# A change to a kernel

A Trainium2 kernel in raw Bass. Each change is traced through the code before it is run; then its result is given, and at the end why.

## The inputs

From the reference program:

~~~python
kernel_name = 'mk_gnn_preln_d4_gnn_r16_a83d61'
~~~

The reference program's inputs, by name, type and shape:

~~~text
x: float32 [3125, 128]
src: int32 [50000]
dst: int32 [50000]
edge_weight: float32 [50000]
L0_gnn_W0: float32 [128, 64]
L0_gnn_b0: float32 [64]
L0_gnn_W1: float32 [128, 64]
L0_gnn_b1: float32 [64]
L0_gnn_fc0: float32 [64, 1]
L0_gnn_bf0: float32 [1]
L0_gnn_fc1: float32 [64, 1]
L0_gnn_bf1: float32 [1]
L1_gnn_W_lin: float32 [128, 128]
L1_gnn_b_lin: float32 [128]
L1_gnn_W_att: float32 [256, 4]
L1_gnn_b_att: float32 [4]
L2_gnn_Wq1: float32 [128, 512]
L2_gnn_bq1: float32 [512]
L2_gnn_Wk1: float32 [128, 512]
L2_gnn_bk1: float32 [512]
L2_gnn_Wv1: float32 [128, 512]
L2_gnn_bv1: float32 [512]
L2_gnn_Ws1: float32 [128, 512]
L2_gnn_bs1: float32 [512]
L2_gnn_Wq2: float32 [512, 256]
L2_gnn_bq2: float32 [256]
L2_gnn_Wk2: float32 [512, 256]
L2_gnn_bk2: float32 [256]
L2_gnn_Wv2: float32 [512, 256]
L2_gnn_bv2: float32 [256]
L2_gnn_Ws2: float32 [512, 128]
L2_gnn_bs2: float32 [128]
L3_gnn_ln_gamma: float32 [128]
L3_gnn_ln_beta: float32 [128]
L3_gnn_W: float32 [128, 256]
L3_gnn_b: float32 [128]
~~~

## The kernel

This version passes the check below. Parts that the changes do not touch are left out, as marked.

~~~python
import concourse.bass as bass
from concourse import mybir
from contextlib import ExitStack
class Steps:
    def __init__(self, eng, sem, i, per, first=0):
        self.eng, self.sem, self.start, self.per, self.n = eng, sem, i * per + first, per, 0
    def did(self, ins):
        self.n += 1
        ins.then_inc(self.sem, 1)
    def link(self, ins):
        self.did(ins)
        self.eng.wait_ge(self.sem, self.start + self.n)
    def end(self):
        assert self.n == self.per, (self.n, self.per)
def gnn_stack(nc, a, out):
# ... lines 16 to 19 left out
    P, F = 128, 128
    N, E = x_in.shape[0], src_in.shape[0]
    NB = -(-N // P)
# ... lines 23 to 34 left out
    T = G * U
    TQ = T // 4
# ... lines 37 to 41 left out
    NG = J // HU
# ... lines 43 to 47 left out
    XH = -(-NB * (PER - 1) // HU)
    NX = XH * HU
    assert 0 < EP <= P and P * JM + EP * HU == E and CH * CB == NB and NG % NS == 0 and NG % 2 == 0 and G * U >= (E + NB * (P - 1)) // P
    ctx = ExitStack()
    with ctx:
# ... lines 53 to 86 left out
        def view(base, at, shape, dt=f32):
# ... lines 88 to 99 left out
        def carve(at, shape, dt=f32):
            return view(work, at, shape, dt)
        accf = acc[:, :, :].rearrange("p a b -> p (a b)")
# ... lines 103 to 106 left out
        ring512 = [carve(0, [2 * HU, 512]), view(accf, 0, [2 * HU, 512])]
# ... lines 108 to 116 left out
        rel_x = carve(10240, [NX])
        alpha_x = carve(10240 + NX, [NX, 4])
        window_f = carve(10240 + 5 * NX, [NX])
        window_x = carve(10240 + 6 * NX, [NX], i32)
        tile_x = carve(10240 + 7 * NX, [NX], i32)
        rel_half = carve(10240 + 8 * NX, [2, HU])
        strips_of = carve(10240 + 8 * NX + 2 * HU, [T // 2], i32)
        strips_x = carve(10240 + 8 * NX + 2 * HU + T // 2, [NX // 2], i32)
# ... lines 125 to 140 left out
        earlier = carve(7296, [2, HU * P], bf16)
# ... lines 142 to 176 left out
        pre = accf[:, 0:1 + NB * J]
# ... lines 178 to 180 left out
        fill = [accf[:, f0:f0 + TP * RW[0]], accf[:, f0 + TP * RW[0]:f0 + TP * (RW[0] + RW[1])]]
# ... lines 182 to 188 left out
        XR = 4 * P
        MASKS = 3076
        def masks(n):
            base, at = (accf, 0) if n < 2 else (bigf, 3 * NP)
            return (base[0:TQ, at:at + XR + 1], base[0:TQ, at + 514:at + 515 + XR],
                    *(base[0:TQ, at + 1028 + 512 * c:at + 1540 + 512 * c] for c in range(4)))
        tot = view(accf, 3076, [4, XR])
        pw = view(accf, 5124, [4, XR])
        run = view(accf, 7172, [4, XR])
        keyR = accf[:, 9220:9220 + XR]
        keyS = accf[:, 9732:9732 + T]
        rows = accf[:, 10148:10148 + 12 * (TQ + 1)].rearrange("p (n r) -> p n r", n=12)
        padk = accf[:, 11408:11408 + T]
        shown = carve(0, [XR, 8])
# ... lines 203 to 207 left out
        h_all, hn_all, msg_all = (accf[:, n * NP:(n + 1) * NP].rearrange("p (b f) -> p b f", f=F) for n in range(3))
        bst = view(accf, 3 * NP, [NB, 6])
        mean_var = view(accf, 3 * NP + 160, [NB, 2])
        dev, inv, shift = (accf[:, 3 * NP + 224 + 32 * n:3 * NP + 224 + 32 * n + NB] for n in range(3))
        st = sb("st", [P, 64])
        ps = ctx.enter_context(nc.psum_tensor("ps", [P, 8, 512], f32))
# ... lines 214 to 225 left out
        rest = view(accf, 12000, [NB, 4])
# ... lines 227 to 233 left out
        hT_all = accf[:, NP:2 * NP]
# ... lines 235 to 238 left out
        picks = view(bigf, 0, [4, NX])
        extra_no = view(bigf, 4 * NX, [NX])
        passed = view(bigf, 5 * NX, [4, NX])
        window_of = blk[0]
        ohw = [carve(4480, [HU * P]), carve(5504, [HU * P]), view(bigf, 0, [HU * P]), view(bigf, 22 * P * 4, [HU * P])]
        by_window = accf.rearrange("p (c j) -> p c j", j=WN)
        extras_from, extras_to, window_less_extra = (accf[:, 11408 + 416 * n:11408 + 416 * n + T] for n in range(3))
        assert T <= 416 and NX <= 128
# ... lines 247 to 286 left out
        s_gate = sem("gate")
# ... lines 288 to 312 left out
        def ph(name):
            if name not in made:
                made[name] = sem(name)
            return made[name]
# ... lines 317 to 319 left out
        SHARED = {"L0h1": "sum", "L0h2": "sum", "L3": "sum", "L2A": "dot", "L2D": "dot"}
        HALVES = G * S4
        RING = {"L0h2": 0, "L1C": HALVES, "L2A": 2 * HALVES, "L2C": 3 * HALVES, "L2D": 4 * HALVES + XH, "L2F": 5 * HALVES + XH}
        CLOSED = {"L0h1": 1, "L0h2": 2, "L1C": 3, "L2F": 4, "L3": 5}
        KEPT = {"L0h1": 1, "L1C": 2, "L2C": 3}
        SCORED = {"L1": 1, "L2A": 2, "L2D": 3}
        BANKS = [range(b, min(b + 4, NB)) for b in range(0, NB, 4)]
        NBK = len(BANKS)
        TURNED = {"n0": 0, "n1": CH + 1, "n2": CH + NBK + 2, "n3": 2 * CH + NBK + 3, "n4": 3 * CH + NBK + 4}
        ROOTS = {"n0": 0, "statistics": CH}
        NORMED = {"n1": 0, "n2": NB, "n3": 2 * NB, "n3b": 3 * NB}
        VARS = {"n1": 0, "n2": 1, "n3": 2, "n3b": 3}
        HT = {"n0": 0, "n1": CH, "n2": CH + NBK, "n3b": 2 * CH + NBK, "n4": 3 * CH + NBK}
        MM = {"n0": 0, "n1": CH + 1, "n3": CH + NBK + 1, "n4": 2 * CH + NBK + 1}
        STORED = {"n0": 0, "n2": CH + 1, "n2b": 2 * CH + 2}
        FILLED = {"n2": 0, "n2b": CH, "n3": 2 * CH}
        ROWS = {"n0": 0, "n2": 16 * CH, "n2b": 32 * CH, "n3": 48 * CH}
        FREE = {"n2": 1, "n2b": 2, "n3": 3}
        ROOTD = float(F) ** -0.5
        SORTED = {"keys_ready": 1, "degrees": 2, "bases": 3, "ends": 4}
# ... lines 340 to 345 stand in the diff
            return EARLIER.get(name, 0) * G * S4 + half_no(i, h)
        def sig(name, what):
            return ph(SHARED.get(name, name) + what)
        def credit(eng, name, what, n):
            if name not in EARLIER:
                eng.sem_inc(sig(name, what), n)
        def gathered(name, i):
            return (rounds[name] * G + i + 1) * HU * 16
        def copied(i, h):
            return (2 * (NG // 2) if h < 2 else 2 * G) * 16 + (i + 1) * 16
        def reloaded(i, h):
            return copied(G - 1, h) + (i + 1) * 16
        def extras_loaded(e):
            return reloaded(G - 1, e % S4) + (e // S4 + 1) * HU * 16
        def values_copied(i, h):
            return reloaded(G - 1, h) + -(-(XH - h) // S4) * HU * 16 + (i + 1) * 16
        def values_reloaded(i, h):
            return values_copied(G - 1, h) + (i + 1) * 16
        def kv_slots(h):
            return ring512[h // 2][:, (h % 2) * HU:(h % 2 + 1) * HU, :]
# ... lines 366 to 390 left out
        def _(sp):
# ... lines 392 to 449 left out
            def rel_rows_out(o):
                sp.wait_ge(s_rele, 2 if o == 0 else 3)
                sp.dma_start(relT_dram[o].rearrange("(q r) e -> r q e", q=4), relTs[0:TQ, :, :]).then_inc(s_relw, 16)
                if o == 0:
                    sp.dma_start(dloT_dram.rearrange("(q r) e -> r q e", q=4), dloTs[0:TQ, :, :]).then_inc(s_relw, 16)
# ... lines 455 to 475 left out
            sp.dma_start(pos_dram.rearrange("(r x) f -> r (x f)", x=XR), shown[0:TQ, :, :].rearrange("p x f -> p (x f)")).then_inc(ph("pos_written"), 16)
# ... lines 477 to 586 left out
        def _(pool):
# ... lines 588 to 602 left out
            def gate(s, n):
                pool.wait_ge(s, n)
                pool.sem_inc(s_gate, 1)
            def scatter(o):
# ... lines 607 to 621 left out
                def group(i, h, nxt, free):
                    gate(s_cp, (o * (NG - 1) + i * NS + h) * 2 + 2)
# ... lines 624 to 636 left out
                for h in range(NS):
                    gate(s_sc[h], (o + 1) * SENT[h] * HU * 16)
                pool.sem_inc(s_scd, 1)
            def gathers(name, o, table, width, landing):
# ... lines 641 to 655 left out
                def half(i, h, nxt, again):
                    gate(ph("indices"), r * G * S4 + half_no(i, h) + 1)
                    if name in RING:
                        gate(ph("ring_free"), RING[name] + half_no(i, h) + 1)
                        if name == "L2A" and not (isinstance(i, int) and i == 0):
                            gate(s_rows[h], copied(i - 1, h))
                        if name == "L2D" and not (isinstance(i, int) and i == 0):
                            gate(s_rows[h], values_copied(i - 1, h))
                        if name == "L2D" and isinstance(i, int) and i == 0 and h >= 2:
                            gate(ph("n2b_evac"), NB + 2 + (h - 1) * HU)
                    elif not (isinstance(i, int) and i == 0):
                        gate(sig(name, "_product"), nth(name, i, h) - S4 + 3)
# ... lines 668 to 679 left out
            gate(s_filled, 32)
            scatter(0)
            gate(s_rec, 16)
            gate(ph("node_rows"), ROWS["n0"] + 16 * CH)
            gate(ph("rows_ready"), 2 * NG)
            gathers("L0h1", 0, t_v0, 128, ring)
            gate(ph("v1_table"), 16)
            gathers("L0h2", 0, t_v1, 65, ring)
            scatter(1)
            gate(ph("pos_written"), 16)
            for b in range(NB):
                nc.gpsimd.indirect_dma_start(
                    node1[:, b, 4:12], None, pos_dram,
                    bass.IndirectOffsetOnAxis(ap=node_pos[:, b:b + 1], axis=0)).then_inc(s_sc[b // CB], 16)
            gate(ph("xl_table"), 16 + 16 * NS)
            gathers("L1C", 1, t_xl, 140, ring140)
            gate(ph("node_rows"), ROWS["n2"] + 16 * CH)
            gathers("L2A", 1, t_h2, F, ring)
            gate(ph("sm_turned"), 5)
            nc.gpsimd.iota(extra_no, [[1, NX]], base=0, channel_multiplier=0, allow_small_or_imprecise_dtypes=True).then_inc(ph("extra_numbers"), 1)
            gate(ph("extra_numbers"), 1)
            gate(ph("tile_cols_kept"), 1)
            for to, c in ((picks, 0), (passed, 1)):
                for q in range(4):
# ... lines 704 to 718 stand in the diff
                return v.unsqueeze(len(v.shape)).to_broadcast(list(v.shape) + [n])
            def one_hots_l2c(m, h, rel, weights, used):
                s = h % 2
                if used:
                    gate(ph("L2C_product"), (m - 4) * HU + HU)
                gate(ph("L2C_plain"), m + 1)
                nc.gpsimd.tensor_tensor(ohw[h].rearrange("p (k h j) -> p k h j", h=4, j=WN),
                                        in_window[:, s, :].rearrange("p (k j) -> p k j", j=WN).unsqueeze(2).to_broadcast([P, HU, 4, WN]),
                                        spread(weights, WN), ALU.mult).then_inc(ph("L2C_onehot"), 1)
            gate(ph("L2C_onehot"), 2)
            for h in (2, 3):
                one_hots_l2c(h, h, rel_w[:, tiles_of(0, h)], alpha[:, tiles_of(0, h), :], False)
            with pool.Fori(1, G) as i:
                for h in range(S4):
                    one_hots_l2c(half_no(i, h), h, rel_w[:, tiles_of(i, h)], alpha[:, tiles_of(i, h), :], True)
            for e in range(XH):
                at = slice(e * HU, (e + 1) * HU)
# ... lines 736 to 741 stand in the diff
        def _(dve):
            V = nc.vector
            flow = Steps(dve, ph("flow"), 0, 0)
            link = flow.link
            def bc(v, n):
                return v.unsqueeze(len(v.shape)).to_broadcast(list(v.shape) + [n])
            link(V.memset(kI, NP))
            link(V.memset(oI, NP))
            link(V.memset(wF, 0.0))
            link(V.memset(fill[0], 0.0))
            link(V.memset(fill[1], 0.0))
            V.memset(bv4[:, :, :], 0.0)
            V.memset(fill[0].rearrange("p (t w) -> p t w", w=RW[0])[:, :, 1], -1.0)
            V.memset(fill[1].rearrange("p (t w) -> p t w", w=RW[1])[:, :, 1], -1.0).then_inc(s_pad, 1)
            V.memset(x[:, NFULL, :], 0.0).then_inc(s_xz, 1)
            link(V.memset(zero_s[:, :], 0.0))
            dve.wait_ge(s_cst, 10)
            link(V.tensor_scalar(flag0, pidx[:, 0:1], float(EP), None, ALU.is_ge))
            link(V.tensor_scalar(padb[:, JM:JE], padb[:, JM:JE], flag0[:, 0:1], None, ALU.mult))
            link(V.tensor_copy(iota_s, iota_f[:, :]))
# ... lines 762 to 869 left out
            def layer_norm(s, xin, root_ready, to=hs):
# ... lines 871 to 877 left out
                s.link(V.reciprocal(st[:, 40:40 + CB], st[:, 32:32 + CB]))
# ... lines 879 to 909 left out
            with dve.Fori(0, CH) as i:
# ... lines 911 to 914 left out
                s.end()
# ... lines 916 to 933 left out
            def encode(hop, agg, dg):
# ... lines 935 to 940 left out
                link(V.reciprocal(r, t))
# ... lines 942 to 957 left out
            def statistics(stage, wait=None):
# ... lines 959 to 969 left out
                link(V.reciprocal(inv, dev))
# ... lines 971 to 1036 left out
            def windows_of_tiles():
                first_key = ps[:, 6, 0:T]
                gap, last = accf[:, 3076:3076 + T], accf[:, 3508:3508 + T]
                keyI, endI = (accf[:, 3940 + 432 * n:3940 + 432 * n + T].bitcast(i32) for n in range(2))
# ... lines 1041 to 1052 left out
            def window_tables():
                link(V.scalar_tensor_tensor(rel_w, window_of[:, :], float(-WN), keyS, ALU.mult, ALU.add))
                dve.wait_ge(ph("extra_rows"), 1)
                link(V.tensor_tensor(window_f, ps[:, 4, NX:2 * NX], extra_no, ALU.add))
                link(V.tensor_scalar(window_f, window_f, float(NWIN - 1), None, ALU.min))
                link(V.scalar_tensor_tensor(rel_x, window_f, float(-WN), ps[:, 4, 0:NX], ALU.mult, ALU.add))
                shifted, shifted_x = extras_from.bitcast(i32), extras_to[0:1, 0:NX].bitcast(i32)
                link(V.tensor_single_scalar(shifted, window_of[:, :], 2, ALU.arith_shift_right))
                link(V.scalar_tensor_tensor(window_of[:, :], shifted, float(3 * PER), window_of[:, :], ALU.mult, ALU.add))
# ... lines 1062 to 1067 left out
                link(V.tensor_copy(tile_x[0:1, :], ps[0:1, 4, 2 * NX:3 * NX]))
                dve.sem_inc(ph("extras_known"), 1)
            def softmax_keys(n, o, H):
                R = TQ
                keep, brk, lead, notlead, trail, nottrail = masks(n)
# ... lines 1073 to 1079 left out
                ky = keyR[0:R, :]
                link(V.tensor_tensor(keep[:, 1:XR], ky[:, 1:XR], ky[:, 0:XR - 1], ALU.is_equal))
                link(V.tensor_scalar(brk, keep, -1.0, BIG, ALU.add, ALU.mult))
                link(V.tensor_scalar(lead, ky, ky[:, 0:1], None, ALU.is_equal))
                link(V.tensor_scalar(notlead, lead, -1.0, BIG, ALU.add, ALU.mult))
                link(V.tensor_scalar(trail, ky, ky[:, XR - 1:XR], None, ALU.is_equal))
                link(V.tensor_scalar(nottrail, trail, -1.0, BIG, ALU.add, ALU.mult))
                (KF, KL, CONT, ONE, A1, B1, AN, BN, CNN) = (rows[0:H, k, :] for k in range(9))
# ... lines 1088 to 1091 left out
                link(V.tensor_tensor(CONT[:, 1:R], KF[:, 1:R], KL[:, 0:R - 1], ALU.is_equal))
                link(V.tensor_tensor(ONE[:, 0:R], KF[:, 0:R], KL[:, 0:R], ALU.is_equal))
                link(V.tensor_tensor(A1[:, 0:R], CONT[:, 0:R], ONE[:, 0:R], ALU.mult))
                link(V.tensor_tensor(B1[:, 0:R], CONT[:, 1:R + 1], ONE[:, 0:R], ALU.mult))
                link(V.tensor_scalar(AN[:, 0:R], A1[:, 0:R], -1.0, BIG, ALU.add, ALU.mult))
                link(V.tensor_scalar(BN[:, 0:R], B1[:, 0:R], -1.0, BIG, ALU.add, ALU.mult))
                link(V.tensor_scalar(CNN, CONT, -1.0, BIG, ALU.add, ALU.mult))
            def softmax(n, H, show):
                R = TQ
                keep, brk, lead, notlead, trail, nottrail = masks(n)
                (CONT, _, A1, B1, AN, BN, CNN, RUN, CR, DR) = (rows[0:H, k, :] for k in range(2, 12))
                dve.sem_inc(ph("sm_scores"), 1)
                back = slice(None, None, -1)
                def spread(h):
                    link(V.tensor_tensor_scan(tot[0:R, h, back], brk[:, 1:XR + 1][:, back], run[0:R, h, back], -BIG, ALU.add, ALU.max))
                for h in range(H):
                    dve.wait_ge(ph("sm_turned"), (0, 4, 8)[n] + h + 1)
                    link(V.tensor_tensor_scan(run[0:R, h, :], brk[:, 0:XR], ps[0:R, h, :], -BIG, ALU.add, ALU.max))
                    spread(h)
                dve.sem_inc(ph("sm_local"), 1)
                mf, ml = ps[0:H, 5, 3 * P:3 * P + R], ps[0:H, 5, 2 * P:2 * P + R]
                dve.wait_ge(ph("sm_row_ends"), 2 * n + 1)
                link(V.tensor_tensor_scan(RUN[:, 0:R], AN[:, 0:R], ml, -BIG, ALU.add, ALU.max))
                link(V.memset(CR[:, 0:1], -BIG))
                link(V.tensor_tensor(CR[:, 1:R], RUN[:, 0:R - 1], CNN[:, 1:R], ALU.add))
                link(V.tensor_tensor_scan(RUN[:, 0:R][:, back], BN[:, 0:R][:, back], mf[:, back], -BIG, ALU.add, ALU.max))
                link(V.memset(DR[:, R - 1:R], -BIG))
                link(V.tensor_tensor(DR[:, 0:R - 1], RUN[:, 1:R], CNN[:, 1:R], ALU.add))
                dve.sem_inc(ph("sm_carry"), 1)
                dve.wait_ge(ph("sm_carried"), 2 * n + 1)
                for h in range(H):
                    mx_h = shown[0:R, :, h] if show else tot[0:R, h, :]
# ... lines 1124 to 1132 stand in the diff
                dve.wait_ge(ph("sm_row_ends"), 2 * n + 2)
                link(V.tensor_tensor_scan(RUN[:, 0:R], A1[:, 0:R], ml, 0.0, ALU.mult, ALU.add))
                link(V.memset(CR[:, 0:1], 0.0))
                link(V.tensor_tensor(CR[:, 1:R], RUN[:, 0:R - 1], CONT[:, 1:R], ALU.mult))
                link(V.tensor_tensor_scan(RUN[:, 0:R][:, back], B1[:, 0:R][:, back], mf[:, back], 0.0, ALU.mult, ALU.add))
# ... lines 1138 to 1156 stand in the diff
            records(1)
            def looked_up(name, i, h):
                v = looked[:, h % 2, :].rearrange("p (k f) -> p k f", f=4)
                dve.wait_ge(sig(name, "_looked"), half_no(i, h) + 3)
                V.tensor_reduce(v, ps[:, 7, 0:HU * 12].rearrange("p (k c f) -> p k f c", c=3, f=4), AX,
                                ALU.add).then_inc(ph(name + "_read"), 1)
                dve.wait_ge(ph(name + "_read"), half_no(i, h) + 2)
                return v
            def messages_first(i, h):
                s = h % 2
                dve.wait_ge(ph("L1C_looked"), half_no(i, h) + 1)
                rel_one_hots("L1C", i, h, ohTb[:, s, :]).then_inc(ph("rel_used"), 1)
                dve.wait_ge(ph("L1C_product"), half_no(i, h) + 1)
                one_hots(oh[:, s * HU:(s + 1) * HU, :], 1, i, h).then_inc(ph("L1C_onehot"), 1)
            def messages(i, h):
                s = Steps(dve, ph("L1C_dve"), i, 5 * S4)
                s.n = 5 * h
                pl = looked_up("L1C", i, h)
                dve.wait_ge(s_gath[h], gathered("L1C", i))
                z = zE[:, h % 2, :, :]
# ... lines 1177 to 1266 left out
            def of_extras(e):
                at = slice(e * HU, (e + 1) * HU)
                return HALVES + e, e % 2, rel_x[:, at], alpha_x[:, at, :], e % S4, strips_x, e * QU
            def windows_at(table, first):
                top = (NB - 1) * 4 * PER + PER - 1
                why = "strips are node numbers over 32, at most the last block's last, in pairs"
                pairs = nc.values_load_multi_w_load_instructions(
                    table[0:1, ds(first, QU)], engines=[mybir.EngineType.DVE], min_val=0, max_val=top * STRIP + top,
                    skip_runtime_bounds_check_because=why)[1]
                low = [nc.s_assert_within(v & (STRIP - 1), 0, top, skip_runtime_bounds_check_because=why) for v in pairs]
                return [w for v, l in zip(pairs, low) for w in (l, v // STRIP)]
            def values_l2c(now, later, nxt, windows):
                m, s, _, _, _, table, first = now
                windows = windows or windows_at(table, first)
                to_come = None
                for k in range(HU):
                    part = by_window[:, ds(windows[k], 4, PER), :]
                    V.lower_ap(part)
                    dve.wait_ge(ph("L2C_product"), m * HU + k + 1)
                    dve.wait_ge(ph("L2C_added"), m * HU + k + HU)
                    V.tensor_tensor(part, part, ps[:, k, 0:4 * WN].rearrange("p (h j) -> p h j", j=WN), ALU.add).then_inc(ph("L2C_added"), 1)
                    if k == HU - 2 and nxt:
                        to_come = windows_at(nxt[5], nxt[6])
# ... lines 1290 to 1303 stand in the diff
                    windows = values_l2c(of_tiles(i, h), of_tiles(i, h + 2) if h < 2 else of_tiles(i + 1, h - 2),
                                         of_tiles(i, h + 1) if h < S4 - 1 else None, windows)
            windows = None
            for h in range(S4):
                windows = values_l2c(of_tiles(G - 1, h), of_tiles(G - 1, h + 2) if h < 2 else of_extras(h - 2),
                                     of_tiles(G - 1, h + 1) if h < S4 - 1 else of_extras(0), windows)
            for e in range(XH):
                windows = values_l2c(of_extras(e), of_extras(e + 2) if e < XH - 2 else None, of_extras(e + 1) if e < XH - 1 else None, windows)
            dve.wait_ge(ph("L2C_added"), T + NX + HU)
            dve.sem_inc(ph("kept"), 1)
            dve.wait_ge(ph("wl2"), 144)
            link(V.tensor_scalar(bl2[:, 0:256], bl2[:, 0:256], ROOTD, None, ALU.mult))
            dve.sem_inc(ph("node_stored"), 1)
            for i in range(CH):
                for b in range(CB):
                    n = i * CB + b
                    dve.wait_ge(ph("n2b_mm"), n + 1)
                    if b == 0 and i >= 2:
                        dve.wait_ge(ph("node_stored"), STORED["n2b"] + i)
                    V.tensor_tensor(kv[i % 2][:, b, :], ps[:, 6 * (n % 2), :], bl2[:, 256:768],
                                    ALU.add).then_inc(ph("n2b_evac"), 1)
# ... lines 1325 to 1377 left out
            link(V.reciprocal(sums[:, :, 2], sums[:, :, 1]))
            link(V.reciprocal(sums[:, :, 3], sums[:, :, 0]))
# ... lines 1380 to 1430 left out
        def _(act):
            A = nc.scalar
            act.sem_inc(ph("counts_kept"), 2)
            def keep_counts(o):
                act.wait_ge(ph("keyT_turned"), o + 1)
                A.activation(loTs[0:JQ, :, :].rearrange("p q e -> p (q e)"), ps[0:JQ, 7, :], ACT.Copy).then_inc(ph("keyT_copied"), 1)
                with act.Fori(0, NG // 2) as i:
                    for s in (0, 1):
                        act.wait_ge(ph("counted"), o * NG + i * 2 + s + 3)
                        A.activation(counts[:, :, ds(i * 2 * HU + s * HU, HU)],
                                     ps[:, 4 + s, 0:HU * NB].rearrange("p (k b) -> p b k", b=NB), ACT.Copy).then_inc(ph("counts_kept"), 1)
            def high_bases(o):
                act.wait_ge(ph("sort_steps"), SORTED["bases"] + o * 4)
                with act.Fori(0, NG // 2) as i:
                    for s in (0, 1):
                        act.wait_ge(ph("found"), o * NG + i * 2 + s + 1)
                        A.activation(base_hi[:, s, :].rearrange("p (k b) -> p k b", b=NB), bases_of(i, s),
                                     ACT.Copy).then_inc(ph("base_high"), 1)
# ... lines 1449 to 1452 left out
            with act.Fori(0, CH) as i:
# ... lines 1454 to 1457 left out
                A.activation(hT, psf[:, 0:CN], ACT.Copy).then_inc(ph("node_hT"), 1)
                act.wait_ge(ph("node_mm"), MM["n0"] + i + 2)
                act.wait_ge(ph("node_stored"), STORED["n0"] + i + 1)
                A.activation(vs.rearrange("p b f -> p (b f)"), psf[:, 1024:1024 + CN], ACT.Copy).then_inc(ph("n0_evac"), 1)
# ... lines 1462 to 1465 left out
            A.activation(relTs[0:TQ, :, :].rearrange("p q e -> p (q e)"), ps[0:TQ, 7, :], ACT.Copy).then_inc(s_rele, 1)
            act.wait_ge(s_relp, 2)
            A.activation(dloTs[0:TQ, :, :].rearrange("p q e -> p (q e)"), ps[0:TQ, 6, :], ACT.Copy).then_inc(s_rele, 1)
            act.wait_ge(s_w0, 128)
            for hop in (0, 1):
                act.wait_ge(ph("l0e_sum"), hop + 1)
                A.activation(l0_small[:, 4, 0:NB], l0_small[:, 3, 0:NB], ACT.Sigmoid,
                             bias=bf_b[:, hop:hop + 1]).then_inc(ph("l0e_gate"), 1)
            act.wait_ge(s_wt, NWT * 16)
            act.wait_ge(s_wT, 1)
            A.activation(wqT[:, :, :].rearrange("p h f -> p (h f)"), ps[:, 7, :], ACT.Copy, scale=ROOTD)
            A.activation(wkT[:, :, 0:F], ps[:, 6, :].rearrange("p (h f) -> p h f", h=4), ACT.Copy)
            A.activation(bq1T[:, :], bq1T[:, :], ACT.Copy, scale=ROOTD)
            A.activation(wlinT, ps[:, 5, 256:384], ACT.Copy)
            A.activation(w3T[:, :, :].rearrange("p a b -> p (a b)"), ps[:, 5, 0:256], ACT.Copy).then_inc(s_wTe, 1)
            act.wait_ge(s_wT, 2)
            three = ps[:, 7, 0:387].rearrange("p (h f) -> p h f", f=129)
            A.activation(qk_w[:, 0:384].rearrange("p (h f) -> p h f", f=F), three[:, :, 0:F], ACT.Copy)
            A.activation(qk_w[:, 384:512], ps[:, 6, 0:F], ACT.Copy)
            A.activation(qk_b[:, 0:3], three[:, :, F], ACT.Copy)
            A.activation(qk_b[:, 3:4], ps[:, 6, F:129], ACT.Copy)
            A.activation(qk_rows[:, 0:3, :].rearrange("p h f -> p (h f)"), ps[:, 5, 0:387], ACT.Copy)
            A.activation(watt[:, :], ps[:, 6, 258:266], ACT.Copy)
            A.activation(att_rows[:, :], ps[:, 6, 266:274], ACT.Copy)
            A.activation(qk_rows[:, 3, :], ps[:, 6, 129:258], ACT.Copy).then_inc(s_wTe, 1)
            def root(stage):
                act.wait_ge(ph("node_stats"), VARS[stage] * 2 + 1)
                A.activation(dev, dev, ACT.Sqrt).then_inc(ph("node_root"), 1)
                act.wait_ge(ph("node_stats"), VARS[stage] * 2 + 2)
            def norm(stage, i, to, what, x_):
                for b in range(i * CB, (i + 1) * CB):
                    A.activation(to[:, b, :], x_[:, b, :], what, bias=shift[:, b:b + 1], scale=inv[:, b:b + 1]).then_inc(ph("node_normed"), 1)
            root("n1")
            for i in range(CH):
                norm("n1", i, h_all, ACT.Relu, x)
            for n, bank in enumerate(BANKS):
                act.wait_ge(ph("node_turned"), TURNED["n1"] + n + 2)
                part = slice(bank[0] * P, (bank[-1] + 1) * P)
                A.activation(hT_all[:, part], psf[:, part], ACT.Copy).then_inc(ph("node_hT"), 1)
            def softmax_keys(n, H):
                act.wait_ge(ph("sm_keys_turned"), n + 1)
                A.activation(keyR[0:TQ, :], ps[0:TQ, 4, :], ACT.Copy).then_inc(ph("sm_keys_copied"), 1)
                act.wait_ge(ph("sm_ends_turned"), n + 1)
                A.activation(rows[0:H, 0, 0:TQ], ps[0:H, 5, 0:TQ], ACT.Copy)
                A.activation(rows[0:H, 1, 0:TQ], ps[0:H, 5, P:P + TQ], ACT.Copy).then_inc(ph("sm_ends_copied"), 1)
            def softmax(n, H, show, factor=1.0):
                if n == 1:
# ... lines 1513 to 1527 stand in the diff
            act.wait_ge(s_relw, 32)
            A.activation(relTs[0:TQ, :, :].rearrange("p q e -> p (q e)"), ps[0:TQ, 7, :], ACT.Copy).then_inc(s_rele, 1)
            def exp_l1c(i, h):
                act.wait_ge(ph("L1C_dve"), half_no(i, h) * 5 + 3)
                A.activation(pE[:, h % 2, :, 0:4], zE[:, h % 2, :, :], ACT.Exp).then_inc(ph("L1C_exp"), 1)
            each_half(act, exp_l1c)
            def keep_h2(i):
                act.wait_ge(ph("node_normed"), NORMED["n2"] + (i + 1) * CB)
                act.sem_inc(ph("node_filled"), 1)
                act.wait_ge(ph("node_turned"), TURNED["n2"] + i + 2)
                A.activation(h2T[:, i * CN:(i + 1) * CN], psf[:, 0:CN], ACT.Copy).then_inc(ph("node_hT"), 1)
            root("n2")
            norm("n2", 0, h_all, ACT.Relu, x)
            for i in range(CH):
                if i + 1 < CH:
                    norm("n2", i + 1, h_all, ACT.Relu, x)
                keep_h2(i)
            def sum_heads(i, h):
                s = h % 2
                m = half_no(i, h)
                act.wait_ge(sig("L2A", "_scored"), m + 1)
                for k in range(HU):
                    act.wait_ge(sig("L2A", "_multiplied"), m * HU + k + 5)
                    for hd in (2, 3):
                        q = prod[:, k % 4, hd * P:(hd + 1) * P]
                        ins = A.activation(q, q, ACT.Copy, accum_out=aS[:, s * HU + k, hd:hd + 1])
# ... lines 1554 to 1558 left out
            def plain_l2c(m, s, rel):
                act.wait_ge(ph("L2C_onehot"), m - 1)
                A.activation(rel_half[:, s, :], rel, ACT.Copy).then_inc(ph("L2C_rel"), 1)
                act.wait_ge(ph("L2C_rel"), m - 1)
                for k in range(HU):
                    A.activation(in_window[:, s, k * WN:(k + 1) * WN], iota_f[:, 0:WN], ACT.Square, bias=rel_half[:, s, k:k + 1],
                                 scale=-1.0).then_inc(ph("L2C_square"), 1)
                act.wait_ge(ph("L2C_square"), (m - 1) * HU)
                A.activation(in_window[:, s, :], in_window[:, s, :], ACT.Relu, bias=one_column[:, 0:1], scale=-1.0).then_inc(ph("L2C_plain"), 1)
# ... lines 1568 to 1575 left out
            def keep_flags(i):
                act.wait_ge(ph("n2b_fl"), i + 1)
                A.activation(flT[0:12, i % 2, :], psf[0:12, 1024:1024 + CN], ACT.Copy).then_inc(ph("n2b_flT"), 1)
            act.wait_ge(ph("kept"), KEPT["L2C"])
            keep_flags(0)
            for i in range(CH):
                for h in range(4):
                    act.wait_ge(ph("n2b_o"), i * 4 + h + 1)
                    at = 2048 - 1024 * (h % 2)
                    A.activation(acc[:, i * CB:(i + 1) * CB, h * P:(h + 1) * P], psf[:, at:at + CN].rearrange("p (b f) -> p b f", f=P),
                                 ACT.Relu, bias=bs1T[:, h:h + 1]).then_inc(ph("n2b_h1"), 1)
# ... lines 1587 to 1593 left out
            def scale_l2f(i, h):
# ... lines 1595 to 1598 left out
                for k in range(HU):
                    v = ring256[:, h * HU + k, 0:F]
                    A.activation(v, v, ACT.Copy, scale=relw[:, s, k, 1:2]).then_inc(ph("L2F_scaled"), 1)
# ... lines 1602 to 1608 left out
            for i in range(CH):
                act.wait_ge(ph("node_turned"), TURNED["n3"] + i + 2)
                A.activation(h2T[:, i * CN:(i + 1) * CN], psf[:, 0:CN], ACT.Copy).then_inc(ph("node_hT"), 1)
            for i in range(CH):
                act.wait_ge(ph("node_turned"), TURNED["n4"] + i + 2)
                A.activation(h2T[:, i * CN:(i + 1) * CN], psf[:, 2048 * (i % 2):2048 * (i % 2) + CN], ACT.Copy).then_inc(ph("node_hT"), 1)
        @block.tensor
        def _(pe):
# ... lines 1617 to 1637 left out
            def find(o):
# ... lines 1639 to 1659 left out
                end = NG // 2 - 1
# ... lines 1661 to 1663 left out
                with pe.Fori(0, end) as i:
# ... lines 1665 to 1668 left out
                add_up(end, 1)
# ... lines 1670 to 1720 left out
            def rel_transpose(v, bank):
                for q in range(4):
                    last = M.transpose(ps[0:TQ, bank, q * P:(q + 1) * P], v[:, q * TQ:(q + 1) * TQ], ident[:, :])
# ... lines 1724 to 1794 left out
            def softmax_keys(n, H):
                pe.wait_ge(ph("sm_keys"), n + 1)
                for q in range(4):
                    last = M.transpose(ps[0:TQ, 4, q * P:(q + 1) * P], keyS.rearrange("p (r q) -> p r q", q=4)[:, :, q], ident[:, :])
# ... lines 1799 to 1802 left out
                M.transpose(ps[0:H, 5, 0:TQ], keyR[0:TQ, 0:1].to_broadcast([TQ, H]), ident[0:TQ, 0:TQ])
                M.transpose(ps[0:H, 5, P:P + TQ], keyR[0:TQ, XR - 1:XR].to_broadcast([TQ, H]), ident[0:TQ, 0:TQ]).then_inc(ph("sm_ends_turned"), 1)
            def softmax(n, H, show):
                pe.wait_ge(ph("sm_scores"), n + 1)
                for h in range(H):
                    for q in range(4):
                        last = M.transpose(ps[0:TQ, h, q * P:(q + 1) * P], alpha[:, :, h].rearrange("p (r q) -> p r q", q=4)[:, :, q], ident[:, :])
                    last.then_inc(ph("sm_turned"), 1)
                if n == 1:
                    pe.wait_ge(ph("extras_counted"), 1)
                    for c, row in enumerate((extras_from, extras_to, window_less_extra)):
                        for q in range(4):
                            last = M.transpose(ps[0:TQ, 4, c * 4 + q:c * 4 + q + 1], row[0:1, :].rearrange("p (r q) -> p r q", q=4)[:, :, q],
                                               ident[0:1, 0:1])
                    last.then_inc(ph("tile_cols_turned"), 1)
                for part in (0, 1):
                    pe.wait_ge(ph("sm_local"), 2 * n + part + 1)
                    M.transpose(ps[0:H, 5, 2 * P:2 * P + TQ], tot[0:TQ, 0:H, XR - 1], ident[0:TQ, 0:TQ])
                    M.transpose(ps[0:H, 5, 3 * P:3 * P + TQ], tot[0:TQ, 0:H, 0], ident[0:TQ, 0:TQ]).then_inc(ph("sm_row_ends"), 1)
                    pe.wait_ge(ph("sm_carry"), 2 * n + part + 1)
                    M.transpose(ps[0:TQ, 6, 0:H], rows[0:H, 10, 0:TQ], ident[0:H, 0:H])
                    M.transpose(ps[0:TQ, 6, 8:8 + H], rows[0:H, 11, 0:TQ], ident[0:H, 0:H]).then_inc(ph("sm_carried"), 1)
                    if n == 1 and part == 0:
                        pe.wait_ge(ph("picks_made"), 1)
                        for c, of in enumerate((lambda q: keyR[0:TQ, q * P:(q + 1) * P],
                                                lambda q: tile_cols[0:TQ, 2, q:q + 1].to_broadcast([TQ, P]),
                                                lambda q: tile_no[0:TQ, q:q + 1].to_broadcast([TQ, P]))):
                            for q in range(4):
                                last = M.matmul(ps[:, 4, c * NX:(c + 1) * NX], of(q), picks[0:TQ, q, :], start=q == 0, stop=q == 3)
                        last.then_inc(ph("extra_rows"), 1)
                if not show:
                    for h in range(H):
# ... lines 1835 to 1843 stand in the diff
                pe.wait_ge(ph("rel_used"), rel_rounds[name] * G * S4 + half_no(i, h) + 3)
                pe.wait_ge(ph(name + "_read"), half_no(i, h) + 1)
                table = node12[:, :, :, :].rearrange("p b c f -> p b (c f)")
                for k in range(HU):
                    last = M.matmul(ps[:, 7, k * 12:(k + 1) * 12].unsqueeze(1), one_hots[:, h % 2, k * P:(k + 1) * P],
                                    table[:, ds(blocks[k], 1), :], start=True, stop=True)
                last.then_inc(sig(name, "_looked"), 1)
            def blocks_of(o, i, h):
                return loaded_blocks(mybir.EngineType.PE, o, i, h)
            pe.wait_ge(ph("rel_ready"), 2)
            rel_transpose(relF, 7)
            pe.wait_ge(s_rele, 3)
            pe.wait_ge(ph("sums_zero"), 2)
            for what in ("_product", "_looked"):
                pe.sem_inc(ph("L1C" + what), 2)
            pe.sem_inc(ph("L1C_read"), 1)
            open_sums(7, True)
            def look_c(i, h):
                look_up("L1C", i, h, blocks_of(1, i, h), ohTb)
            def sums_c(i, h):
# ... lines 1864 to 1890 left out
                for b in range(CB):
                    nodes = h2T[:, i * CN + b * P:i * CN + (b + 1) * P]
                    M.matmul(ps[:, 7, b * 4:(b + 1) * 4], nodes, qk_b[:, :], start=True, stop=True)
                    M.matmul(ps[:, 2 + b, :], nodes, qk_w[:, :], start=True, stop=True).then_inc(ph("n2_qk"), 1)
            pe.wait_ge(ph("stage_free"), FREE["n2"])
            pe.sem_inc(ph("L2A_read"), 1)
            pe.sem_inc(sig("L2A", "_looked"), 2)
            pe.sem_inc(ph("L2A_summed"), 4)
            pe.sem_inc(sig("L2A", "_multiplied"), 4)
            pe.sem_inc(sig("L2A", "_reduced"), 4)
            def queries_l2a(i, h):
                s = h % 2
                m = half_no(i, h)
                blocks = blocks_of(1, i, h)
                pe.wait_ge(ph("rel_used"), rel_rounds["L2A"] * G * S4 + m + 3)
                for k in range(HU):
                    pe.wait_ge(sig("L2A", "_multiplied"), m * HU + k + 1)
                    M.matmul(ps[:, k % 4, :].unsqueeze(1), ohT[:, s, k * P:(k + 1) * P], big[:, ds(blocks[k], 1), :],
                             start=True, stop=True).then_inc(sig("L2A", "_q"), 1)
                look_up("L2A", i, h, blocks, ohTq)
# ... lines 1911 to 1916 stand in the diff
                pe.wait_ge(ph("L2C_onehot"), m + 1)
                for k in range(HU):
                    pe.wait_ge(ph("L2C_added"), m * HU + k + 1)
                    M.matmul(ps[:, k, 0:4 * WN], ring[:, h * HU + k, :], ohw[h][:, k * P:(k + 1) * P],
                             start=True, stop=True).then_inc(ph("L2C_product"), 1)
            each_half(pe, lambda i, h: values_l2c(half_no(i, h), h, reloaded(i, h)))
            for e in range(XH):
                values_l2c(HALVES + e, e % S4, extras_loaded(e))
            def turn_flags(i):
                for b in range(CB):
                    last = M.transpose(psf[0:12, 1024 + b * P:1024 + (b + 1) * P], flags[:, i * CB + b, :], ident[:, :])
                last.then_inc(ph("n2b_fl"), 1)
            def by_heads(n, to, weights):
                for h in range(4):
                    last = M.matmul(to, acc[:, n, h * P:(h + 1) * P], weights(h), start=h == 0, stop=h == 3)
                return last
            pe.wait_ge(ph("n2b_ready"), 1)
            pe.wait_ge(ph("kept"), KEPT["L2C"])
            turn_flags(0)
            pe.wait_ge(ph("wl2"), 144)
# ... lines 1937 to 2041 left out
~~~

## The check

Each version is built for the chip and then run in the instruction-level simulator with its race detector on. The run must end, and the outputs must be finite and agree with the reference within bounds. A version can fail by a data race, a semaphore race, a deadlock, NaN or inf, wrong values, a read of memory that it has not written, or a refusal by the build. The simulator fills memory that was never written with NaN and refuses most reads of bytes that still belong to an earlier tile.

## Change 1, to the kernel above

~~~diff
--- before.py
+++ after.py
@@ -340,6 +340,16 @@
         SENT = [NG // NS - (h == NS - 1) for h in range(NS)]
         VALUES = [2 * SENT[g] * HU * 16 + CB * 16 for g in range(NS)]
         assert NS == CH
+        HEADS = (4, 4, 2)
+        def softmax_order(H):
+            late = [step for h in range(H) for step in ([("merged", h)] + ([("inverse", h - 1)] if h else []))]
+            return [("shifted", h) for h in range(H)] + late + [("inverse", H - 1)]
+        def sm_step(n, what, h):
+            return sum(len(softmax_order(H)) for H in HEADS[:n]) + softmax_order(HEADS[n]).index((what, h)) + 1
+        def sm_made(n, what, h):
+            return 2 * sum(HEADS[:n]) + (HEADS[n] if what == "safe" else 0) + h + 1
+        def sm_turned_back(n, h, extras=False):
+            return 8 + h + 1 if n == 2 else 2 * h + 1 + extras
         def half_no(i, h):
             return i * S4 + h
         def nth(name, i, h):
@@ -704,15 +714,29 @@
                     nc.gpsimd.tensor_scalar(to[0:TQ, q, :], extra_no[0:TQ, :], tile_cols[0:TQ, c, q:q + 1], None, ALU.is_ge).then_inc(ph("extra_numbers"), 1)
             gate(ph("extra_numbers"), 9)
             nc.gpsimd.tensor_tensor(picks[0:TQ, :, :], picks[0:TQ, :, :], passed[0:TQ, :, :], ALU.subtract).then_inc(ph("picks_made"), 1)
+            def weights_of(n, h):
+                gate(ph("sm_steps"), sm_step(n, "inverse", h))
+                nc.gpsimd.tensor_tensor(pw[0:TQ, h, :], pw[0:TQ, h, :], tot[0:TQ, h, :], ALU.mult).then_inc(ph("sm_weights"), 1)
             gate(ph("sm_carried"), 4)
+            for at, end in ((0, 1028), (1540, 2052), (2564, 3076), (7172, 9732)):
+                nc.gpsimd.memset(accf[:, at:end], 0.0)
+            nc.gpsimd.memset(accf[:, 10148:11408], 0.0).then_inc(ph("L2C_zeroed"), 1)
+            for h in range(4):
+                weights_of(1, h)
+                if h:
+                    gate(ph("sm_returned"), sm_turned_back(1, h - 1, True))
+                    nc.gpsimd.memset(tot[:, h - 1, :], 0.0)
+                    nc.gpsimd.memset(pw[:, h - 1, :], 0.0).then_inc(ph("L2C_zeroed"), 1)
+            gate(ph("sm_steps"), sm_step(1, "merged", 3))
+            for at in (1028, 2052):
+                nc.gpsimd.memset(accf[:, at:at + 512], 0.0)
+            gate(ph("sm_weights"), 4)
+            nc.gpsimd.memset(tot[:, 3, :], 0.0)
             gate(ph("extras_known"), 1)
-            for at, end in ((0, 1028), (1540, 2052), (2564, 3076)):
+            for at, end in ((9732, 10148), (11408, NB * 512)):
                 nc.gpsimd.memset(accf[:, at:end], 0.0)
-            nc.gpsimd.memset(accf[:, 7172:NB * 512], 0.0).then_inc(ph("L2C_zeroed"), 1)
-            for h in range(3):
-                gate(ph("sm_returned"), h + 1)
-                nc.gpsimd.memset(tot[:, h, :], 0.0)
-                nc.gpsimd.memset(pw[:, h, :], 0.0).then_inc(ph("L2C_zeroed"), 1)
+            gate(ph("sm_returned"), sm_turned_back(1, 3, True))
+            nc.gpsimd.memset(pw[:, 3, :], 0.0).then_inc(ph("L2C_zeroed"), 1)
             gate(ph("sm_back"), 4)
             gate(ph("extras_back"), 4)
             def spread(v, n):
@@ -736,6 +760,8 @@
                 one_hots_l2c(HALVES + e, e % S4, rel_x[:, at], alpha_x[:, at, :], True)
             gate(ph("node_rows"), ROWS["n2b"] + 16 * CH)
             gathers("L2D", 1, t_kv, 512, None)
+            for h in range(2):
+                weights_of(2, h)
             gate(ph("node_rows"), ROWS["n3"] + 16 * CH)
             gathers("L3", 1, t_h3, F, ring)
         @block.vector
@@ -1124,9 +1150,9 @@
                     link(V.scalar_tensor_tensor(tot[0:R, h, :], notlead, ps[0:R, 6, h:h + 1], tot[0:R, h, :], ALU.add, ALU.max))
                     link(V.scalar_tensor_tensor(mx_h, nottrail, ps[0:R, 6, 8 + h:9 + h], tot[0:R, h, :], ALU.add, ALU.max))
                     link(V.tensor_tensor(pw[0:R, h, :], ps[0:R, h, :], mx_h, ALU.subtract))
-                    dve.sem_inc(ph("sm_shifted"), 1)
+                    dve.sem_inc(ph("sm_steps"), 1)
                 for h in range(H):
-                    dve.wait_ge(ph("sm_exp"), (0, 4, 8)[n] + h + 1)
+                    dve.wait_ge(ph("sm_made"), sm_made(n, "exp", h))
                     link(V.tensor_tensor_scan(run[0:R, h, :], keep[:, 0:XR], pw[0:R, h, :], 0.0, ALU.mult, ALU.add))
                     spread(h)
                 dve.sem_inc(ph("sm_local"), 1)
@@ -1138,19 +1164,22 @@
                 link(V.memset(DR[:, R - 1:R], 0.0))
                 link(V.tensor_tensor(DR[:, 0:R - 1], RUN[:, 1:R], CONT[:, 1:R], ALU.mult))
                 dve.sem_inc(ph("sm_carry"), 1)
+                dve.wait_ge(ph("sm_carried"), 2 * n + 2)
+                def merge(h):
+                    link(V.scalar_tensor_tensor(tot[0:R, h, :], lead, ps[0:R, 6, h:h + 1], tot[0:R, h, :], ALU.mult, ALU.add))
+                    link(V.scalar_tensor_tensor(tot[0:R, h, :], trail, ps[0:R, 6, 8 + h:9 + h], tot[0:R, h, :], ALU.mult, ALU.add))
+                    dve.sem_inc(ph("sm_steps"), 1)
+                def inverse(h):
+                    dve.wait_ge(ph("sm_made"), sm_made(n, "safe", h))
+                    link(V.reciprocal(shown[0:R, :, 4 + h] if show else tot[0:R, h, :], tot[0:R, h, :]))
+                    dve.sem_inc(ph("sm_steps"), 1)
+                for h in range(H):
+                    merge(h)
+                    if h:
+                        inverse(h - 1)
+                inverse(H - 1)
                 if n == 1:
                     window_tables()
-                dve.wait_ge(ph("sm_carried"), 2 * n + 2)
-                for h in range(H):
-                    link(V.scalar_tensor_tensor(tot[0:R, h, :], lead, ps[0:R, 6, h:h + 1], tot[0:R, h, :], ALU.mult, ALU.add))
-                    link(V.scalar_tensor_tensor(tot[0:R, h, :], trail, ps[0:R, 6, 8 + h:9 + h], tot[0:R, h, :], ALU.mult, ALU.add))
-                    link(V.tensor_scalar(tot[0:R, h, :], tot[0:R, h, :], 1e-16, None, ALU.add))
-                    if show:
-                        link(V.reciprocal(shown[0:R, :, 4 + h], tot[0:R, h, :]))
-                    else:
-                        link(V.reciprocal(tot[0:R, h, :], tot[0:R, h, :]))
-                        link(V.tensor_tensor(pw[0:R, h, :], pw[0:R, h, :], tot[0:R, h, :], ALU.mult))
-                        dve.sem_inc(ph("sm_weights"), 1)
             softmax_keys(0, 0, 4)
             softmax(0, 4, True)
             dve.sem_inc(ph("scored"), 1)
@@ -1290,14 +1319,11 @@
                 dve.sem_inc(ph("ring_free"), 1)
                 return to_come
             dve.wait_ge(ph("sm_back"), 4)
-            dve.wait_ge(ph("extras_back"), 4)
             for h in (0, 1):
                 plain_one_hots(*of_tiles(0, h)[0:3])
                 weighted_one_hots(*of_tiles(0, h)[0:2], *of_tiles(0, h)[3:5])
-            dve.wait_ge(ph("sm_returned"), 4)
-            for at in (1028, 2052, 4612, 6660):
-                link(V.memset(accf[:, at:at + 512], 0.0))
-            dve.wait_ge(ph("L2C_zeroed"), 4)
+            dve.wait_ge(ph("extras_back"), 4)
+            dve.wait_ge(ph("L2C_zeroed"), 5)
             with dve.Fori(0, G - 1) as i:
                 windows = None
                 for h in range(S4):
@@ -1513,15 +1539,19 @@
                     act.wait_ge(ph("tile_cols_turned"), 1)
                     A.activation(tile_cols[0:TQ, :, :].rearrange("p c q -> p (c q)"), ps[0:TQ, 4, 0:12], ACT.Copy).then_inc(ph("tile_cols_kept"), 1)
                 for h in range(H):
-                    act.wait_ge(ph("sm_shifted"), (0, 4, 8)[n] + h + 1)
-                    A.activation(pw[0:TQ, h, :], pw[0:TQ, h, :], ACT.Exp).then_inc(ph("sm_exp"), 1)
+                    act.wait_ge(ph("sm_steps"), sm_step(n, "shifted", h))
+                    A.activation(pw[0:TQ, h, :], pw[0:TQ, h, :], ACT.Exp).then_inc(ph("sm_made"), 1)
+                for h in range(H):
+                    act.wait_ge(ph("sm_steps"), sm_step(n, "merged", h))
+                    A.activation(tot[0:TQ, h, :], tot[0:TQ, h, :], ACT.Copy, bias=1e-16).then_inc(ph("sm_made"), 1)
                 if not show:
                     for h in range(H):
-                        act.wait_ge(ph("sm_returned"), (0, 0, 4)[n] + h + 1)
-                        if n == 1:
-                            A.activation(alpha_x[:, :, h], ps[:, h, T:T + NX], ACT.Copy).then_inc(ph("extras_back"), 1)
+                        act.wait_ge(ph("sm_returned"), sm_turned_back(n, h))
                         A.activation(alpha[:, :, h].rearrange("p (r q) -> p q r", q=4),
                                      ps[:, h, 0:T].rearrange("p (q r) -> p q r", q=4), ACT.Copy, scale=factor).then_inc(ph("sm_back"), 1)
+                        if n == 1:
+                            act.wait_ge(ph("sm_returned"), sm_turned_back(n, h, True))
+                            A.activation(alpha_x[:, :, h], ps[:, 5 + 2 * (h % 2), 0:NX], ACT.Copy).then_inc(ph("extras_back"), 1)
             softmax_keys(0, 4)
             softmax(0, 4, True)
             act.wait_ge(s_relp, 3)
@@ -1835,9 +1865,13 @@
                         pe.wait_ge(ph("sm_weights"), (0, 0, 4)[n] + h + 1)
                         for q in range(4):
                             last = M.transpose(ps[:, h, q * TQ:(q + 1) * TQ], pw[0:TQ, h, q * P:(q + 1) * P], ident[0:TQ, 0:TQ])
-                        for q in range(4 if n == 1 else 0):
-                            last = M.matmul(ps[:, h, T:T + NX], pw[0:TQ, h, q * P:(q + 1) * P], picks[0:TQ, q, :], start=q == 0, stop=q == 3)
                         last.then_inc(ph("sm_returned"), 1)
+                        if n == 1:
+                            if h >= 2:
+                                pe.wait_ge(ph("extras_back"), h - 1)
+                            for q in range(4):
+                                last = M.matmul(ps[:, 5 + 2 * (h % 2), 0:NX], pw[0:TQ, h, q * P:(q + 1) * P], picks[0:TQ, q, :], start=q == 0, stop=q == 3)
+                            last.then_inc(ph("sm_returned"), 1)
             softmax_keys(0, 4)
             softmax(0, 4, True)
             def look_up(name, i, h, blocks, one_hots):
@@ -1911,6 +1945,7 @@
             softmax_keys(1, 4)
             each_half(pe, queries_l2a)
             softmax(1, 4, False)
+            pe.wait_ge(ph("extras_back"), 4)
             pe.sem_inc(ph("L2C_added"), HU)
             def values_l2c(m, h, loaded):
                 pe.wait_ge(s_rows[h], loaded)
~~~

### Trace

1. The diff, hunk by hunk.
   - Helpers: `softmax_order`, `sm_step`, `sm_made`, `sm_turned_back`.
   - Pool: new `weights_of` (`pw *= tot`, incs `sm_weights`). The accf zeroing is split into pieces and `L2C_zeroed` now totals 5.
   - Pool after `L2D`: `weights_of(2, h)`.
   - DVE: `sm_shifted` becomes `sm_steps`, and `sm_exp` becomes `sm_made`.
   - DVE: merge and inverse are interleaved, the 1e-16 add and the multiply leave, and `window_tables()` moves last.
   - DVE in L2C: `extras_back` is waited for after the first one-hots. The four memsets and `sm_returned` 4 are gone, and `L2C_zeroed` 5 is waited for.
   - ACT: Copy with bias 1e-16 on `tot`. Extras are read from bank 5 or 7.
   - PE: extras matmuls go to banks 5 and 7 with two incs per head, plus a wait for `extras_back` 4 before L2C.

2. Numbers of `sm_steps`. For H=4 the list is shifted 0-3, merged0, merged1, inverse0, merged2, inverse1, merged3, inverse2, inverse3: 12 entries. DVE runs `merge(h)`, then `inverse(h-1)` if h, then `inverse(H-1)`, the same order. Offsets are 0, 12, 24. For H=2 the list is shifted0, shifted1, merged0, merged1, inverse0, inverse1, also as coded. Only DVE increments in the printed code, each time after a `link`, so results have landed. No mixing of incrementers.

3. Numbers of `sm_made`. ACT makes H exps and then H copies, so round n starts at 2·sum: 0, 8, 16. exp h is start+h+1 and safe h is start+H+h+1. Both match ACT's loops, and ACT is the only incrementer.

4. Cycle through merge and safe? ACT copy h needs merged h. `inverse(h-1)` needs copy h-1, whose merge came earlier. For h=3, `merge(3)` follows `inverse(1)`, which needs copy 1, which needs merged1. ACT's exps need only shifted steps, which precede everything. No loop.

5. Is Copy with a bias legal? The Trainium skill's ScalarE page gives ACTIVATE as `func(scale * in + bias)`, with scale and bias allowed as immediates. The tile is fp32 in SBUF and in place; the value equals the old add. Division by zero on empty positions stays guarded. Pool's multiply has two fp32 SBUF operands and no PSUM.

6. `weights_of(n, h)` reads `pw[h]` and `tot[h]`. `tot` was last written by DVE's reciprocal, signalled by inverse h. `pw` was last written by ACT's Exp; DVE waited for that exp before its scan, so the inverse step carries that order too. PE waits `sm_weights` at h+1, or 4+h+1 for n=2. Pool supplies 4 and then 2.

7. First zeroing, after `sm_carried` 4. It covers keep and brk (0-1028), notlead (1540-2052), nottrail (2564-3076), run and keyR (7172-9732), and rows (10148-11408). DVE's last scans of keep, brk and run precede its second `sm_carry`, and PE passed that before incrementing to 4. Rows 10 and 11 are read by the transposes that give 4. keyR is read by the part 0 `extra_rows` matmuls, earlier on PE, whose matmuls complete in order. Does `window_tables` touch these? Its printed lines read keyS (9732 on) and scratch at 11408 on, neither in this batch. Some of its lines are left out.

8. lead (1028-1540) and trail (2052-2564) are read only by merges. They are cleared after merged 3. keyS (9732-10148) and 11408 on are cleared after `extras_known`, which DVE raises at the end of `window_tables`. With T <= 416, TQ <= 104 and rows end at 10148+1260=11408, so the boundaries meet.

9. tot and pw per head. For h=1 Pool waits `sm_returned` 2, for h=2 4, for h=3 6: both PE uses of `pw[h-1]` are done. `tot[h-1]` was read by Pool's own multiply, which PE waited for. `tot[3]` is cleared after `sm_weights` 4 and `pw[3]` after `sm_returned` 8. Coverage is complete: every removed DVE range (1028, 2052, 4612=tot3, 6660=pw3) is now on Pool. `L2C_zeroed` gives 1+3+1=5. The final inc sits on a full-width memset; each Q7 core serves its own 16 partitions in sequence, so it covers the uncounted memsets before it.

10. `sm_returned` in n=1: PE incs after the transposes (2h+1) and after the extras (2h+2). ACT waits 1, 2, 3, 4... in that order. In n=2 it is 9 and 10, which `8 + h + 1` gives. n=0 returns nothing.

11. Banks 5 and 7. Bank 5's row ends were read by DVE before the second `sm_carry`. Bank 7's last L2A lookup was read before `sm_scores`. During the return DVE reads bank 6 (merges) and bank 4 (`window_tables`), PE writes 0-3, 5 and 7, and ACT reads the finished bank. Head 2 reuses bank 5 after `extras_back` 1, head 3 reuses bank 7 after 2. The alpha columns in banks 0-3 are no longer sharing with extras, so ACT's read of bank h does not meet a PE write there.

12. Can PE and ACT lock? PE at h=2 needs `extras_back` 1, which needs ACT to have passed its four safe copies. Those need merges only, and DVE's merges do not wait for PE's returns. Pool's weight 2 needs `sm_returned` 2, given before PE reaches h=2. Closed.

13. Start of L2C. PE's first matmul into bank k needs `L2C_onehot`, raised by DVE after `window_tables`, so bank 4 has been read. It also follows `sm_back` 4, and the new `pe.wait_ge(ph("extras_back"), 4)` protects banks 5 and 7. Does a one-hot overwrite `picks` while head 3's extras matmul reads it? `ohw[2]` at bigf 0 is Pool's, gated by `extras_back` 4. `ohw[0]` and `ohw[1]` lie in work at 4480 and 5504. Where `in_window` lies is left out, so that overlap cannot be traced.

14. Does DVE's early one-hot need extras? It uses `of_tiles`, alpha and rel_w. `alpha_x` is read later, after `extras_back` 4. DVE's first accumulation into accf follows `L2C_zeroed` 5.

15. n=2 on Pool: `weights_of(2, h)` stands after all L2D gathers, which feed the scores, and before L3 gathers, which need later rows. No inversion of order. DVE's lines after that softmax are left out; printed ACT and PE still chain through `sm_weights`, `sm_returned` and `sm_back`.

16. Forecast: nothing traced breaks. The riskiest access is the extras matmul into banks 5 and 7 against the L2C matmuls and ACT's reads, closed by the `extras_back` waits. The small remainder is DVE's earlier one-hots against `picks`, whose addresses are partly unseen. A pass is expected.

Verdict before the run: it passes the check (chance of passing: 80 in 100).

### Result

The version passed the check.

## Why change 1 passed

A near version failed with a data race:

~~~text
PsumBankConflict: PSUM bank conflict (core 0): PE WRITE(ps) and the earlier Activation READ(ps) both use PSUM bank 7, partitions 0-31, and nothing orders them: the earlier instruction is Activation instruction #1214 and engine PE is only synchronized with Activation instructions through #1213.
Prior Instruction I-12315 : ACT Activation wait:S[sm_returned]>=8 out=[dt.float32@work_set+10323:[[11264, 128], [4, 80]]] in=[dt.float32@ps_set+3584:[[4096, 128], [1, 80]], 0, 1, 0] func=ActivationFunctionType.Copy  update:S[extras_back]++1
[cut]
~~~

From that version to this one:

~~~diff
--- before.py
+++ after.py
@@ -1946,4 +1946,5 @@
             each_half(pe, queries_l2a)
             softmax(1, 4, False)
+            pe.wait_ge(ph("extras_back"), 4)
             pe.sem_inc(ph("L2C_added"), HU)
             def values_l2c(m, h, loaded):
~~~

The easiest place to break is the reuse of PSUM bank 7. The extras matmul for head 3 writes `ps[:, 5 + 2 * (h % 2), 0:NX]`, which is bank 7, and ACT copies it out last, after `sm_back` has reached 4. DVE's first L2C one-hots now wait only for `sm_back` 4, because its `extras_back` wait moved below them. So `L2C_onehot` no longer tells PE that ACT has finished. The new `pe.wait_ge(ph("extras_back"), 4)` supplies that order before `ps[:, k, 0:4 * WN]` is written.

The near version lacks exactly that line. Its message names the ACT Copy that waits `sm_returned` >= 8 and increments `extras_back`, reading from element 3584 = 7 * 512, with PE synchronized only through the instruction before, #1213. The PE write is not named; likely it is the first half's L2C matmul at k = 7.

The kernel before the change read extras from bank h ahead of the alpha copy, and DVE waited for `sm_back` 4 and `extras_back` 4 before its one-hots.

The deciding rule is that two engines must be ordered on one bank and quadrant. The message enforces it, and the Trainium skill's PSUM page states it, with a hardware error for an actual overlap. No chip run is shown.

The trace in hindsight. The forecast was right. Step 13 decided it: "the new `pe.wait_ge(ph("extras_back"), 4)` protects banks 5 and 7". The near run confirms this for bank 7; bank 5 is not shown by it.

Step 8 is false in "are read only by merges": `softmax_keys` also reads `lead` and `trail` to make `notlead` and `nottrail`, earlier on DVE, so the clearing after merged 3 remains safe.

The other recounts hold: `sm_steps` offsets 0, 12, 24; `sm_made` offsets 0, 8, 16; `L2C_zeroed` 1+3+1=5; `sm_returned` 8 after round 1.

Steps 7, 13, 14 and 15 rested partly on left-out lines: the rest of `window_tables`, the place of `in_window`, `of_tiles`, and DVE's work after round 2. The pass settles in the simulator the open doubt about the early one-hots.

To carry over. When a consumer engine's wait is moved later and data moves to another PSUM bank, check that the next writer of that bank still has a wait covering the last read; a transitive wait through the third engine may have carried it before.
